# Two gated cross-attention layers and a routed expert layer, with residuals

A Trainium2 kernel in raw Bass, and a series of changes to it. Each change is traced through the code, then its result is given.

Each attention layer first loads its weights in 16 pieces through staging slots in `ptm`. The scalar engine writes a scaled fp16 high half of each piece and the vector engine writes the fp16 remainder; in the second layer the tensor engine first transposes each piece into a bank of `ps_ring`. `batch_block` then runs attention for one batch entry, with scores in `ps_ring`, transposed probabilities in `pt` and head groups alternating between two banks of `ps_pv`, and it also prepares keys, values and queries for the next entry. The expert layer splits expert weights in pairs and accumulates mixed products into `acc`. Named semaphores order the engines throughout, and `clear` is called between phases to reset them.

## The inputs

The reference program's inputs, by name, type and shape:

~~~text
x: float32 [8, 224, 512]
ctx_1024: float32 [8, 750, 512]
mask_SxS2_ff1: float32 [224, 750]
mask_BxSxS2_if1: int32 [8, 224, 750]
g_xattn: float32 [2]
g_ffn: float32 [2]
L0_xattn_Wq: float32 [16, 512, 64]
L0_xattn_bq: float32 [16, 64]
L0_xattn_Wk: float32 [16, 512, 64]
L0_xattn_bk: float32 [16, 64]
L0_xattn_Wv: float32 [16, 512, 64]
L0_xattn_bv: float32 [16, 64]
L0_xattn_Wo: float32 [1024, 512]
L0_xattn_bo: float32 [512]
L0_ffn_attn_mask: bool [2048, 2048]
L0_ffn_Wg: float32 [512, 16]
L0_ffn_Wq: float32 [16, 512, 64]
L0_ffn_bq: float32 [16, 64]
L0_ffn_Wkv: float32 [16, 512, 128]
L0_ffn_bkv: float32 [16, 128]
L0_ffn_Wo: float32 [16, 64, 512]
L0_ffn_bo: float32 [512]
L0_ffn_ln_g: float32 [512]
L0_ffn_ln_b: float32 [512]
L1_xattn_Wq: float32 [512, 512]
L1_xattn_bq: float32 [512]
L1_xattn_Wk: float32 [512, 512]
L1_xattn_bk: float32 [512]
L1_xattn_Wv: float32 [512, 512]
L1_xattn_bv: float32 [512]
L1_xattn_Wo: float32 [512, 512]
L1_xattn_bo: float32 [512]
L1_ffn_router_w: float32 [8, 512]
L1_ffn_expert_weights: float32 [8, 512, 512]
~~~

## The kernel

This version passes the check below. Parts that the changes do not touch are left out, as marked.

~~~python
import concourse.bass as bass
from concourse import mybir
from contextlib import ExitStack
F32 = mybir.dt.float32
F16 = mybir.dt.float16
I32 = mybir.dt.int32
U32 = mybir.dt.uint32
ALU = mybir.AluOpType
ACT = mybir.ActivationFunctionType
AX = mybir.AxisListType
B, S, D = 8, 224, 512
M = 750
H = 16
P = 128
ST, NT = 112, 2
MP, MT = 125, 6
MC = M // 2
KT = D // P
NE = 8
TT = B * S // P
WSCALE = 64.0
EPS = 1e-5
LOW = 3.0e38
class Layer:
    def __init__(self, index, head_dim):
        self.index = index
        self.dh = head_dim
        self.width = H * head_dim
        self.tiles = self.width // P
        self.group = P // head_dim
        self.vchunks = self.width // 512
        self.per_group = self.group * NT
        self.units = H * NT
        self.jobs = [("ctxT", t) for t in range(MT)]
        self.jobs += [("key", j) for j in range(2 * self.tiles)]
        self.jobs += [("value", j) for j in range(MT * self.vchunks)]
        self.jobs += [("xT", t) for t in range(NT)]
        self.jobs += [("query", j) for j in range(self.tiles)]
def flamingo(nc, a, out):
    with ExitStack() as whole:
        def sb(name, shape, dt=F32, ctx=whole):
            return ctx.enter_context(nc.sbuf_tensor(name, shape, dt))
        ps_ring = whole.enter_context(nc.psum_tensor("ps_ring", [P, 4, 512], F32))
        ps_tr = whole.enter_context(nc.psum_tensor("ps_tr", [P, 2, 512], F32))
        ps_pv = whole.enter_context(nc.psum_tensor("ps_pv", [P, 2, 512], F32))
        ident = sb("ident", [P, P])
        gates = sb("gates", [P, 4])
        minus_half = sb("minus_half", [P, 1])
        x_after0 = nc.dram_tensor("x_after0", (B, S, D), F32, kind="Internal").ap()
        x_after1 = nc.dram_tensor("x_after1", (B, S, D), F32, kind="Internal").ap()
        names = ["consts0", "consts1", "gates_loaded"]
        with Sems(nc, names) as s:
            with nc.Block() as block:
                @block.gpsimd
                def _(pool):
                    nc.gpsimd.memset(ident[:, :], 0.0).then_inc(s["consts0"], 1)
                    nc.gpsimd.memset(minus_half[:, :], -0.5).then_inc(s["consts1"], 1)
                    pool.wait_ge(s["consts0"], 1)
                    nc.gpsimd.affine_select(out=ident[:, :], in_=ident[:, :], compare_op=ALU.not_equal, fill=1.0,
                                            base=0, pattern=[[-1, P]], channel_multiplier=1).then_inc(s["consts1"], 1)
                @block.scalar
                def _(act):
                    act.dma_start(gates[:, 0:2], a["g_xattn"].partition_broadcast(P)).then_inc(s["gates_loaded"], 16)
                    act.dma_start(gates[:, 2:4], a["g_ffn"].partition_broadcast(P)).then_inc(s["gates_loaded"], 16)
                    act.wait_ge(s["gates_loaded"], 32)
                    nc.scalar.activation(gates[:, :], gates[:, :], ACT.Tanh).then_inc(s["consts1"], 1)
            clear(nc, s)
        shared = dict(ident=ident, gates=gates, minus_half=minus_half, ps_ring=ps_ring, ps_tr=ps_tr, ps_pv=ps_pv)
        attention_layer(nc, a, shared, Layer(0, 64), a["x"], x_after0)
        attention_layer(nc, a, shared, Layer(1, 32), x_after0, x_after1)
        expert_layer(nc, a, shared, x_after1, out)
class Sems:
    def __init__(self, nc, names):
        self.nc, self.names, self.stack = nc, names, ExitStack()
    def __enter__(self):
        return {n: self.stack.enter_context(self.nc.semaphore(n)) for n in self.names}
    def __exit__(self, *exc):
        return self.stack.__exit__(*exc)
def clear(nc, sems):
    with nc.Block() as block:
        @block.sync
        def _(sp):
            for x in sems.values():
                sp.sem_clear(x)
def attention_layer(nc, a, shared, L, x_in, x_out):
    ident, gates, minus_half = shared["ident"], shared["gates"], shared["minus_half"]
    ps_ring, ps_tr, ps_pv = shared["ps_ring"], shared["ps_tr"], shared["ps_pv"]
    T, G, DH, U, PG = L.tiles, L.group, L.dh, L.units, L.per_group
    first = L.index == 0
    p = f"L{L.index}_"
    w = {n: a[f"L{L.index}_xattn_{n}"] for n in ("Wq", "Wk", "Wv", "Wo", "bq", "bk", "bv", "bo")}
    gate_attn = gates[:, L.index:L.index + 1]
    with ExitStack() as ctx:
        def sb(name, shape, dt=F32):
            return ctx.enter_context(nc.sbuf_tensor(p + name, shape, dt))
        wh = {n: sb(n + "h", [P, KT, L.width], F16) for n in ("Wq", "Wk", "Wv")}
        wl = {n: sb(n + "l", [P, KT, L.width], F16) for n in ("Wq", "Wk", "Wv")}
        wh["Wo"], wl["Wo"] = sb("Woh", [P, T, D], F16), sb("Wol", [P, T, D], F16)
        bq, bk, bv = sb("bq", [P, T]), sb("bk", [P, T]), sb("bv", [P, T])
        bo = sb("bo", [ST, D])
        gate_out = sb("gate_out", [P, 1])
        sel = sb("sel", [H, T, P])
        khi, klo = sb("khi", [P, T, M], F16), sb("klo", [P, T, M], F16)
        v = sb("v", [MP, MT, L.width])
        qhi, qlo = sb("qhi", [P, H, S], F16), sb("qlo", [P, H, S], F16)
        q32 = sb("q32", [P, 2, S])
        negmask = sb("negmask", [ST, NT, M])
        mask_int = None if first else sb("mask_int", [ST, NT, M], I32)
        xq = sb("xq", [ST, NT, D])
        xr = sb("xr", [ST, NT, D])
        xT_hi, xT_lo = sb("xThi", [P, KT, S], F16), sb("xTlo", [P, KT, S], F16)
        scratch = sb("scratch", [ST, D])
        slots = sb("slots", [P, MT * D])
        ctx_stage = slots[0:MP, :].rearrange("p (t d) -> p t d", t=MT)
        ptm = sb("ptm", [P, 2 * MT * G * S])
        pt = ptm[0:MP, :].rearrange("p (b t g n) -> p b t g n", b=2, t=MT, g=G)
        half16 = ptm[:, :].bitcast(F16)
        o0 = KT * M
        cT_hi = half16[:, 0:o0].rearrange("p (t m) -> p t m", t=KT)
        cT_lo = half16[:, o0:2 * o0].rearrange("p (t m) -> p t m", t=KT)
        o1 = 2 * o0
        o2 = o1 + T * S
        ao_hi = half16[:, o1:o2].rearrange("p (j n) -> p j n", j=T)
        ao_lo = half16[:, o2:o2 + T * S].rearrange("p (j n) -> p j n", j=T)
        ao = sb("ao", [P, T, S])
        mins = sb("mins", [ST, U])
        sums = sb("sums", [ST, NT, H])
        rsum = sb("rsum", [ST, NT, H])
        rT = sb("rT", [H, S])
        stats = sb("stats", [ST, 3, NT, 6])
        mv = sb("mv", [ST, 3, NT, 2])
        rstd = sb("rstd", [ST, 3, NT, 2])
        ln_g = sb("ln_g", [ST, D]) if first else None
        ln_b = sb("ln_b", [ST, D]) if first else None
        def slot(u):
            return slots[0:ST, (u % 4) * M:(u % 4 + 1) * M]
        NS = 5
        piece_size = KT * L.width // 4
        staged = ptm[:, 0:NS * piece_size].rearrange("p (t n) -> p t n", t=NS)
        pieces = [(n, i) for n in ("Wk", "Wv", "Wq", "Wo") for i in range(4)]
        names = [f"piece{i}" for i in range(NS)] + ["piece_tr", "piece_hi", "piece_lo", "small", "sel_steps",
                                                    "zeroed", "scaled", "bo_loaded", "mask_done"]
        def piece_slot(i):
            return staged[:, i % NS, :]
        def piece_of(dst, n, i):
            if first and n == "Wo":
                return dst[n][:, i * T // 4:(i + 1) * T // 4, :]
            if first:
                return dst[n][:, i, :].rearrange("p (a n) -> p a n", a=1)
            return dst[n][:, :, i * P:(i + 1) * P]
        with Sems(nc, names) as s:
            with nc.Block() as block:
                @block.sync
                def _(sp):
                    for c, (n, i) in enumerate(pieces):
                        if c >= NS:
                            if first:
                                sp.wait_ge(s["piece_lo"], c - NS + 1)
                            else:
                                sp.wait_ge(s["piece_tr"], c - NS + 1)
                        dst = piece_slot(c)
                        loaded = s[f"piece{c % NS}"]
                        if not first:
                            sp.dma_start(dst, w[n][i * P:(i + 1) * P, :]).then_inc(loaded, 16)
                        elif n != "Wo":
                            sp.dma_start(dst.rearrange("p (h e) -> p h e", h=H),
                                         w[n][:, i * P:(i + 1) * P, :].rearrange("h d e -> d h e")).then_inc(loaded, 16)
                        else:
                            wo = w["Wo"].rearrange("(e j g) n -> g e j n", j=T, g=G)
                            for g in range(G):
                                sp.dma_start(dst.rearrange("p (j n) -> p j n", j=2)[g * DH:(g + 1) * DH, :, :],
                                             wo[g, :, 2 * i:2 * i + 2, :]).then_inc(loaded, 16)
                @block.scalar
                def _(act):
                    act.dma_start(bq[:, :], flat(w["bq"]).rearrange("(j p) -> p j", p=P),
                                  allow_slow_non_contiguous=True).then_inc(s["small"], 16)
                    act.dma_start(bk[:, :], flat(w["bk"]).rearrange("(j p) -> p j", p=P),
                                  allow_slow_non_contiguous=True).then_inc(s["small"], 16)
                    act.dma_start(bv[:, :], flat(w["bv"]).rearrange("(j p) -> p j", p=P),
                                  allow_slow_non_contiguous=True).then_inc(s["small"], 16)
                    act.dma_start(bo[:, :], w["bo"].partition_broadcast(ST)).then_inc(s["small"], 16)
                    if first:
                        act.dma_start(ln_g[:, :], a["L0_ffn_ln_g"].partition_broadcast(ST)).then_inc(s["small"], 16)
                        act.dma_start(ln_b[:, :], a["L0_ffn_ln_b"].partition_broadcast(ST)).then_inc(s["small"], 16)
                        act.dma_start(negmask[:, :, :], a["mask_SxS2_ff1"].rearrange("(t p) m -> p t m", p=ST))\
                           .then_inc(s["small"], 16)
                    for c, (n, i) in enumerate(pieces):
                        if first:
                            act.wait_ge(s[f"piece{c % NS}"], piece_arrivals(pieces, c, NS, first, G))
                            src = piece_slot(c).rearrange("p (a n) -> p a n", a=T // 4 if n == "Wo" else 1)
                        else:
                            act.wait_ge(s["piece_tr"], c + 1)
                            src = ps_ring[:, c % 4, :].rearrange("p (t n) -> p t n", t=KT)
                        nc.scalar.activation(piece_of(wh, n, i), src, ACT.Copy, scale=WSCALE).then_inc(s["piece_hi"], 1)
                @block.tensor
                def _(pe):
                    if first:
                        return
                    for c, (n, i) in enumerate(pieces):
                        pe.wait_ge(s[f"piece{c % NS}"], piece_arrivals(pieces, c, NS, first, G))
                        if c >= 4:
                            pe.wait_ge(s["piece_lo"], c - 3)
                        for t in range(KT):
                            last = nc.tensor.transpose(ps_ring[:, c % 4, t * P:(t + 1) * P],
                                                       piece_slot(c)[:, t * P:(t + 1) * P], ident[:, :])
                        last.then_inc(s["piece_tr"], 1)
                @block.vector
                def _(dve):
                    dve.wait_ge(s["small"], 16 * (7 if first else 4))
                    nc.vector.tensor_scalar(bq[:, :], bq[:, :], WSCALE, None, ALU.mult).then_inc(s["scaled"], 1)
                    nc.vector.tensor_scalar(bk[:, :], bk[:, :], WSCALE, None, ALU.mult).then_inc(s["scaled"], 1)
                    nc.vector.tensor_scalar(bo[:, :], bo[:, :], WSCALE, None, ALU.mult).then_inc(s["scaled"], 1)
                    nc.vector.tensor_scalar(gate_out[:, :], gate_attn, 1.0 / WSCALE, None, ALU.mult)\
                      .then_inc(s["scaled"], 1)
                    if first:
                        nc.vector.tensor_scalar(negmask[:, :, :], negmask[:, :, :], -1.0, -1.0e10 * WSCALE,
                                                ALU.add, ALU.mult).then_inc(s["scaled"], 1)
                    for c, (n, i) in enumerate(pieces):
                        dve.wait_ge(s["piece_hi"], c + 1)
                        if first:
                            src = piece_slot(c).rearrange("p (a n) -> p a n", a=T // 4 if n == "Wo" else 1)
                        else:
                            src = ps_ring[:, c % 4, :].rearrange("p (t n) -> p t n", t=KT)
                        nc.vector.scalar_tensor_tensor(out=piece_of(wl, n, i), in0=src, scalar=WSCALE,
                                                       in1=piece_of(wh, n, i), op0=ALU.mult, op1=ALU.subtract)\
                          .then_inc(s["piece_lo"], 1)
                @block.gpsimd
                def _(pool):
                    nc.gpsimd.memset(qhi[:, :, :], 0.0).then_inc(s["zeroed"], 1)
                    nc.gpsimd.memset(qlo[:, :, :], 0.0).then_inc(s["zeroed"], 1)
                    nc.gpsimd.memset(sel[:, :, :], 1.0).then_inc(s["sel_steps"], 1)
                    pool.wait_ge(s["sel_steps"], 1)
                    nc.gpsimd.affine_select(out=sel[:, :, :], in_=sel[:, :, :], compare_op=ALU.is_ge, fill=0.0,
                                            base=0, pattern=[[P, T], [1, P]], channel_multiplier=-DH)\
                      .then_inc(s["sel_steps"], 1)
                    pool.wait_ge(s["sel_steps"], 2)
                    nc.gpsimd.affine_select(out=sel[:, :, :], in_=sel[:, :, :], compare_op=ALU.is_ge, fill=0.0,
                                            base=DH - 1, pattern=[[-P, T], [-1, P]], channel_multiplier=DH)\
                      .then_inc(s["sel_steps"], 1)
            clear(nc, s)
        names = ["res_loaded", "xq_loaded", "ctx_loaded0", "ctx_loaded1", "ctx_loaded2", "mask_loaded", "mask_ready", "scores_ready", "ttr_done",
                 "exp_done", "tr_a", "tr_b", "pt_a", "pt_b", "pv_ready", "pv_saved", "rsum_done", "rT_ready",
                 "rT_saved", "bc_ready", "norm_done", "ao_hi_done", "ao_lo_done", "o_ready", "res_added",
                 "x_stats", "x_mv", "xn_pool", "xn_done", "f_stats", "f_mv", "fin_pool", "fin_step", "x_ready",
                 "stored", "ring_full", "hi_done", "ring_free", "q_hi_done", "q_lo_done"]
        def batch_block(s, cur, nxt):
            attn, kv = cur is not None, nxt is not None
            jobs = L.jobs
            with nc.Block() as block:
                @block.sync
                def _(sp):
                    if attn:
                        sp.dma_start(xr[:, :, :], x_in[cur].rearrange("(t p) d -> p t d", p=ST))\
                          .then_inc(s["res_loaded"], 16)
                    if kv:
                        sp.dma_start(xq[:, :, :], x_in[nxt].rearrange("(t p) d -> p t d", p=ST))\
                          .then_inc(s["xq_loaded"], 16)
                        if not first:
                            sp.dma_start(mask_int[:, :, :],
                                         a["mask_BxSxS2_if1"][nxt].rearrange("(t p) m -> p t m", p=ST))\
                              .then_inc(s["mask_loaded"], 16)
                        if attn:
                            sp.wait_ge(s["tr_b"], U)
                        src = a["ctx_1024"][nxt].rearrange("(t p) d -> p t d", p=MP)
                        for t in range(0, MT, 2):
                            sp.dma_start(ctx_stage[0:112, t:t + 2, :], src[0:112, t:t + 2, :])\
                              .then_inc(s[f"ctx_loaded{t // 2}"], 16)
                            sp.dma_start(ctx_stage[112:MP, t:t + 2, :], src[112:MP, t:t + 2, :])\
                              .then_inc(s[f"ctx_loaded{t // 2}"], 16)
                    if attn:
                        sp.wait_ge(s["x_ready"], NT)
                        sp.dma_start(x_out[cur].rearrange("(t p) d -> p t d", p=ST), xr[:, :, :])\
                          .then_inc(s["stored"], 16)
                        sp.wait_ge(s["stored"], 16)
                @block.tensor
                def _(pe):
                    def scores(u):
# ... lines 278 to 280 left out
                        for c in range(2):
                            o = ps_ring[0:ST, 2 * (u % 2) + c, 0:MC]
                            q_hi, q_lo = (x[:, h, nt * ST:(nt + 1) * ST] for x in (qhi, qlo))
                            k_hi, k_lo = (x[:, h // G, c * MC:(c + 1) * MC] for x in (khi, klo))
                            nc.tensor.matmul(o, q_hi, k_hi, start=True, stop=False)
                            nc.tensor.matmul(o, q_hi, k_lo, start=False, stop=False)
                            last = nc.tensor.matmul(o, q_lo, k_hi, start=False, stop=True)
                        last.then_inc(s["scores_ready"], 1)
                    def transposes(u):
                        pe.wait_ge(s["exp_done"], u + 1)
                        for half, (ready, saved) in enumerate((("tr_a", "pt_a"), ("tr_b", "pt_b"))):
                            if u >= 1:
                                pe.wait_ge(s[saved], u)
                            for t in range(3):
                                m = 3 * half + t
                                last = nc.tensor.transpose(ps_tr[0:MP, half, t * ST:(t + 1) * ST],
                                                           slot(u)[:, m * MP:(m + 1) * MP], ident[0:ST, 0:ST])
                            last.then_inc(s[ready], 1)
                    def values(g, k):
                        if k == 0:
                            pe.wait_ge(s["pt_a"], PG * (g + 1))
                            pe.wait_ge(s["pt_b"], PG * (g + 1))
                            if g >= 2:
                                pe.wait_ge(s["pv_saved"], g - 1)
                        for i in range(3 * k, 3 * k + 3):
                            m, b = i // G, i % G
                            h = g * G + b
                            last = nc.tensor.matmul(ps_pv[b * DH:(b + 1) * DH, g % 2, 0:S],
                                                    v[:, m, h * DH:(h + 1) * DH], pt[:, g % 2, m, b, :],
                                                    start=(m == 0), stop=(m == MT - 1),
                                                    tile_position=(0, b * DH), skip_group_check=True)
                        if k == PG - 1:
                            last.then_inc(s["pv_ready"], 1)
                    if attn:
                        for step in range(U + 2 + PG):
# ... lines 316 to 322 left out
                        pe.wait_ge(s["rsum_done"], 1)
                        pe.wait_ge(s["pv_saved"], T - 1)
                        for nt in range(NT):
                            last = nc.tensor.transpose(ps_pv[0:H, 0, nt * ST:(nt + 1) * ST], rsum[:, nt, :],
# ... lines 327 to 351 left out
                    for r, (kind, j) in enumerate(jobs):
# ... lines 353 to 365 left out
                        elif kind == "key":
                            if j == 0:
                                pe.wait_ge(s["ring_free"], MT)
                            e, c = j // 2, j % 2
                            for t in range(KT):
# ... lines 371 to 394 left out
                def _(act):
                    if attn:
                        for step in range(U + 2):
                            if step >= 2:
# ... lines 399 to 401 left out
                                if u % PG == 0 and g >= 2:
                                    act.wait_ge(s["pv_ready"], g - 1)
                                nc.scalar.activation(
                                    pt[:, g % 2, 0:3, head_of(u, G) % G, tile_of(u, G) * ST:(tile_of(u, G) + 1) * ST],
# ... lines 406 to 420 left out
                    for r, (kind, j) in enumerate(jobs):
                        if kind == "value":
                            continue
                        if kind == "query":
# ... lines 425 to 428 left out
                            last.then_inc(s["q_hi_done"], 1)
                            continue
                        act.wait_ge(s["ring_full"], r + 1)
                        o = ps_ring[:, r % 4, :]
                        if kind == "ctxT":
                            nc.scalar.activation(cT_hi[:, :, j * MP:(j + 1) * MP],
                                                 o[:, 0:KT * MP].rearrange("p (t n) -> p t n", t=KT), ACT.Copy)\
                                .then_inc(s["hi_done"], 1)
                        elif kind == "xT":
                            nc.scalar.activation(xT_hi[:, :, j * ST:(j + 1) * ST],
                                                 o[:, 0:KT * ST].rearrange("p (t n) -> p t n", t=KT), ACT.Copy)\
                                .then_inc(s["hi_done"], 1)
                        else:
                            e, c = j // 2, j % 2
                            nc.scalar.activation(khi[:, e, c * MC:(c + 1) * MC], o[:, 0:MC], ACT.Identity,
                                                 bias=bk[:, e:e + 1]).then_inc(s["hi_done"], 1)
                @block.vector
                def _(dve):
                    def norm_stats(which, x, nt, done, step):
                        nc.vector.bn_stats(stats[:, which, nt, :], x).then_inc(s[done + "_stats"], 1)
                        dve.wait_ge(s[done + "_stats"], step)
                        nc.vector.bn_aggr(mv[:, which, nt, :], stats[:, which, nt, :]).then_inc(s[done + "_mv"], 1)
                    def residual(nt):
                        dve.wait_ge(s["o_ready"], nt + 1)
                        if nt == 0:
                            dve.wait_ge(s["res_loaded"], 16)
                        else:
                            dve.wait_ge(s["res_added"], 2 * nt)
                        nc.vector.tensor_tensor(scratch[:, :], ps_tr[0:ST, nt, :], bo[:, :], ALU.add)\
# ... lines 458 to 462 left out
                        last.then_inc(s["res_added"], 1)
                        if first:
                            dve.wait_ge(s["res_added"], 2 * nt + 2)
                            norm_stats(1, xr[:, nt, :], nt, "f", nt + 1)
                    def second_norm(nt):
                        dve.wait_ge(s["fin_step"], nt + 1)
                        norm_stats(2, fin_tmp(nt), nt, "f", NT + nt + 1)
                    if attn:
                        for step in range(U + 3 + PG):
                            if step < U:
                                u = step
                                dve.wait_ge(s["scores_ready"], u + 1)
                                if u >= 4:
                                    dve.wait_ge(s["tr_b"], u - 3)
                                nc.vector.tensor_tensor_reduce(
# ... lines 478 to 481 left out
                                    accum_out=mins[:, u:u + 1]).then_inc(s["ttr_done"], 1)
                            if 0 <= step - 2 < U:
                                u = step - 2
                                g = u // PG
                                dve.wait_ge(s["tr_b"], u + 1)
                                if u % PG == 0 and g >= 2:
                                    dve.wait_ge(s["pv_ready"], g - 1)
                                nc.vector.tensor_copy(
                                    pt[:, g % 2, 3:6, head_of(u, G) % G, tile_of(u, G) * ST:(tile_of(u, G) + 1) * ST],
                                    ps_tr[0:MP, 1, 0:3 * ST].rearrange("p (t n) -> p t n", t=3))\
                                    .then_inc(s["pt_b"], 1)
                            if kv and step in (4, 5):
                                if step == 4:
                                    dve.wait_ge(s["xq_loaded"], 16)
                                norm_stats(0, xq[:, step - 4, :], step - 4, "x", step - 3)
                            if step == U + 2:
                                dve.wait_ge(s["exp_done"], U)
                                nc.vector.reciprocal(rsum[:, :, :], sums[:, :, :]).then_inc(s["rsum_done"], 1)
                            g, k = divmod(step - 3 - PG, PG)
                            if g >= 0 and k == PG - 1 or step == U + 2 + PG:
                                g = T - 1 if step == U + 2 + PG else g
                                dve.wait_ge(s["pv_ready"], g + 1)
                                nc.vector.tensor_copy(ao[:, g, :], ps_pv[:, g % 2, 0:S])\
                                  .then_inc(s["pv_saved"], 1)
                        dve.wait_ge(s["rT_ready"], 1)
                        nc.vector.tensor_scalar(rT[:, :], ps_pv[0:H, 0, 0:S], 1.0 / WSCALE, None, ALU.mult)\
                          .then_inc(s["rT_saved"], 1)
                        dve.wait_ge(s["pv_saved"], T)
                        for q in range(T // 2):
                            dve.wait_ge(s["bc_ready"], q + 1)
                            two = ao[:, 2 * q:2 * q + 2, :]
                            nc.vector.tensor_tensor(two, two,
                                                    ps_ring[:, q, 0:2 * S].rearrange("p (j n) -> p j n", j=2),
                                                    ALU.mult).then_inc(s["norm_done"], 1)
                        for j in range(T):
                            dve.wait_ge(s["ao_hi_done"], j + 1)
                            nc.vector.scalar_tensor_tensor(out=ao_lo[:, j, :], in0=ao[:, j, :], scalar=bv[:, j:j + 1],
                                                           in1=ao_hi[:, j, :], op0=ALU.add, op1=ALU.subtract)\
                              .then_inc(s["ao_lo_done"], 1)
                    elif kv:
                        dve.wait_ge(s["xq_loaded"], 16)
                        for nt in range(NT):
                            norm_stats(0, xq[:, nt, :], nt, "x", nt + 1)
                    if not kv:
                        for nt in range(NT):
                            residual(nt)
                        if first:
                            for nt in range(NT):
                                second_norm(nt)
                        return
                    his = 0
                    for r, (kind, j) in enumerate(jobs):
                        o = ps_ring[:, r % 4, :]
                        if kind in ("ctxT", "xT"):
                            his += 1
                            dve.wait_ge(s["hi_done"], his)
                            n = MP if kind == "ctxT" else ST
                            hi, lo = (cT_hi, cT_lo) if kind == "ctxT" else (xT_hi, xT_lo)
                            nc.vector.tensor_tensor(lo[:, :, j * n:(j + 1) * n],
                                                    o[:, 0:KT * n].rearrange("p (t n) -> p t n", t=KT),
                                                    hi[:, :, j * n:(j + 1) * n], ALU.subtract)\
                              .then_inc(s["ring_free"], 1)
                        elif kind == "key":
# ... lines 545 to 547 left out
                            cols = slice(c * MC, (c + 1) * MC)
                            nc.vector.scalar_tensor_tensor(out=klo[:, e, cols], in0=o[:, 0:MC], scalar=bk[:, e:e + 1],
                                                           in1=khi[:, e, cols], op0=ALU.add, op1=ALU.subtract)\
                              .then_inc(s["ring_free"], 1)
                            if attn and j < NT:
                                residual(j)
                            if attn and first and 4 <= j < 4 + NT:
                                second_norm(j - 4)
                        elif kind == "value":
                            dve.wait_ge(s["ring_full"], r + 1)
                            m, c = j // L.vchunks, j % L.vchunks
                            nc.vector.tensor_copy(v[:, m, c * 512:(c + 1) * 512], o[0:MP, :])\
                              .then_inc(s["ring_free"], 1)
                        else:
                            dve.wait_ge(s["ring_full"], r + 1)
                            nc.vector.tensor_scalar(q32[:, j % 2, :], o[:, 0:S], bq[:, j:j + 1],
# ... lines 564 to 572 left out
                def _(pool):
                    def standardise(out_, in_, which, nt, done, step, count):
                        pool.wait_ge(s[done[0]], step)
                        var, mean = mv[:, which, nt, 1:2], mv[:, which, nt, 0:1]
                        r, nm = rstd[:, which, nt, 0:1], rstd[:, which, nt, 1:2]
                        nc.gpsimd.tensor_scalar(r, var, EPS, None, ALU.add).then_inc(s[done[1]], 1)
                        nc.gpsimd.tensor_scalar(nm, mean, -1.0, None, ALU.mult).then_inc(s[done[1]], 1)
                        pool.wait_ge(s[done[1]], 3 * count + 2)
                        nc.gpsimd.tensor_tensor(r, r, minus_half[0:ST, :], op=ALU.pow).then_inc(s[done[1]], 1)
                        pool.wait_ge(s[done[1]], 3 * count + 3)
                        return nc.gpsimd.tensor_scalar(out_, in_, nm, r, ALU.add, ALU.mult)
                    if kv:
                        for nt in range(NT):
                            standardise(xq[:, nt, :], xq[:, nt, :], 0, nt, ("x_mv", "xn_pool"), nt + 1, nt)\
                                .then_inc(s["xn_done"], 1)
                        if not first:
                            pool.wait_ge(s["mask_loaded"], 16)
                            if attn:
# ... lines 591 to 616 left out
        def fin_tmp(nt):
            return fin[:, nt, :]
# ... lines 619 to 626 left out
def flat(x):
    return x if len(x.shape) == 1 else x.rearrange("h e -> (h e)")
def head_of(u, group):
    return u // (2 * group) * group + u % group
def tile_of(u, group):
    return u // group % 2
def piece_arrivals(pieces, c, ring, first, group):
    return 16 * sum(group if first and n == "Wo" else 1
                    for k, (n, _) in enumerate(pieces[:c + 1]) if k % ring == c % ring)
def expert_layer(nc, a, shared, x_in, out):
# ... lines 637 to 642 left out
    with ExitStack() as ctx:
        def sb(name, shape, dt=F32):
            return ctx.enter_context(nc.sbuf_tensor("E_" + name, shape, dt))
# ... lines 646 to 668 left out
        with Sems(nc, names) as s:
            with nc.Block() as block:
                @block.sync
                def _(sp):
                    sp.dma_start(router[:, :], a["L1_ffn_router_w"]).then_inc(s["router_loaded"], 16)
                    half = TT // 2
                    sp.dma_start(acc[:, 0:half, :], x_tiles[:, 0:half, :]).then_inc(s["x_loaded0"], 16)
                    sp.dma_start(acc[:, half:TT, :], x_tiles[:, half:TT, :]).then_inc(s["x_loaded1"], 16)
                    sp.dma_start(stage[:, 0, :, :], experts[0].rearrange("(t p) n -> p t n", p=P))\
                      .then_inc(s["stage0"], 16)
                    sp.dma_start(stage[:, 1, :, :], experts[1].rearrange("(t p) n -> p t n", p=P))\
                      .then_inc(s["stage1"], 16)
                @block.gpsimd
                def _(pool):
                    nc.gpsimd.iota(expert_no[:, :], pattern=[[1, NE]], base=0, channel_multiplier=0,
                                   allow_small_or_imprecise_dtypes=True).then_inc(s["made"], 1)
                    for t in range(TT):
                        pool.wait_ge(s["mv_done"], t + 1)
                        r, nm = rstd[:, t, 0:1], rstd[:, t, 1:2]
                        nc.gpsimd.tensor_scalar(r, mv[:, t, 1:2], EPS, None, ALU.add).then_inc(s["std_steps"], 1)
                        nc.gpsimd.tensor_scalar(nm, mv[:, t, 0:1], -1.0, None, ALU.mult).then_inc(s["std_steps"], 1)
                        pool.wait_ge(s["std_steps"], 3 * t + 2)
                        nc.gpsimd.tensor_tensor(r, r, minus_half[:, :], op=ALU.pow).then_inc(s["std_steps"], 1)
                        pool.wait_ge(s["std_steps"], 3 * t + 3)
                        if t >= 2:
                            pool.wait_ge(s["tr_ready"], t - 1)
                        nc.gpsimd.tensor_scalar(xn[:, t % 2, :], acc[:, t, :], nm, r, ALU.add, ALU.mult)\
                          .then_inc(s["xn_done"], 1)
# ... lines 697 to 727 left out
                def _(act):
                    act.wait_ge(s["rT_ready"], 1)
                    nc.scalar.activation(r_hi[:, :, :], ps_pv[:, 1, 0:KT * NE].rearrange("p (k e) -> p k e", k=KT),
                                         ACT.Copy, scale=WSCALE).then_inc(s["r_hi_done"], 1)
                    for t in range(TT):
                        act.wait_ge(s["tr_ready"], t + 1)
                        nc.scalar.activation(xT_hi[:, t, :, :],
                                             ps_ring[:, t % 4, :].rearrange("p (k n) -> p k n", k=KT), ACT.Copy)\
                            .then_inc(s["hi_done"], 1)
                    for e in range(2):
                        act.wait_ge(s[f"stage{e}"], 16)
                        nc.scalar.activation(w_hi[:, e, :, :], stage[:, e, :, :], ACT.Copy, scale=WSCALE)\
                            .then_inc(s["w_hi_done"], 1)
                    act.wait_ge(s["probs_in"], 1)
                    nc.scalar.activation(probs[:, :, :], probs[:, :, :], ACT.Exp).then_inc(s["exp_done"], 1)
                @block.vector
                def _(dve):
                    steps = [0]
                    def done(instruction):
                        steps[0] += 1
                        instruction.then_inc(s["step"], 1)
                        dve.wait_ge(s["step"], steps[0])
                    done(nc.vector.tensor_scalar(gate_w[:, :], gate, 1.0 / WSCALE, None, ALU.mult))
                    dve.wait_ge(s["r_hi_done"], 1)
# ... lines 752 to 812 left out
        def expert_pair(s, pair, last_pair):
            banks = 4
            with nc.Block() as block:
                @block.sync
                def _(sp):
                    if not last_pair:
                        sp.wait_ge(s["w_lo_done"], 1)
                        sp.dma_start(stage[:, 0, :, :], experts[2 * pair + 2].rearrange("(t p) n -> p t n", p=P))\
                          .then_inc(s["stage_even"], 16)
                        sp.dma_start(stage[:, 1, :, :], experts[2 * pair + 3].rearrange("(t p) n -> p t n", p=P))\
                          .then_inc(s["stage_odd"], 16)
                        sp.wait_ge(s["stage_odd"], 16)
                    else:
                        for t in range(TT):
                            sp.wait_ge(s["acc_done"], TT + t + 1)
                            sp.dma_start(out_tiles[:, t, :], acc[:, t, :]).then_inc(s["stored"], 16)
                        sp.wait_ge(s["stored"], 16 * TT)
                @block.scalar
                def _(act):
                    nc.scalar.activation(w_hi[:, 1, :, :], stage[:, 1, :, :], ACT.Copy, scale=WSCALE)\
                        .then_inc(s["w_hi_done"], 1)
                    if not last_pair:
                        act.wait_ge(s["stage_even"], 16)
                        act.wait_ge(s["out_ready"], TT)
                        nc.scalar.activation(w_hi[:, 0, :, :], stage[:, 0, :, :], ACT.Copy, scale=WSCALE)\
                            .then_inc(s["w_hi_done"], 1)
                @block.tensor
                def _(pe):
                    for e in range(2):
                        if e == 1:
                            pe.wait_ge(s["w_lo_done"], 1)
                        for t in range(TT):
                            n = e * TT + t
                            o = ps_ring[:, n % banks, :]
                            if n >= banks:
                                pe.wait_ge(s["acc_done"], n - banks + 1)
                            for k in range(KT):
                                nc.tensor.matmul(o, xT_hi[:, t, k, :], w_hi[:, e, k, :], start=(k == 0), stop=False)
                                nc.tensor.matmul(o, xT_hi[:, t, k, :], w_lo[:, e, k, :], start=False, stop=False)
                                last = nc.tensor.matmul(o, xT_lo[:, t, k, :], w_hi[:, e, k, :], start=False,
                                                        stop=(k == KT - 1))
                            last.then_inc(s["out_ready"], 1)
                @block.vector
                def _(dve):
                    def split(e, count):
                        dve.wait_ge(s["w_hi_done"], count)
                        nc.vector.scalar_tensor_tensor(out=w_lo[:, e, :, :], in0=stage[:, e, :, :], scalar=WSCALE,
                                                       in1=w_hi[:, e, :, :], op0=ALU.mult, op1=ALU.subtract)\
                          .then_inc(s["w_lo_done"], 1)
                    nc.vector.tensor_copy(mix_now[:, :, :], mix[:, :, bass.ds(pair * 2, 2)] if not last_pair
                                          else mix[:, :, 2 * pair:2 * pair + 2]).then_inc(s["mix_ready"], 1)
                    dve.wait_ge(s["mix_ready"], 1)
                    for n in range(2 * TT):
                        e, t = divmod(n, TT)
                        if n == 1:
                            split(1, 1)
                        if n == TT + 4 and not last_pair:
                            split(0, 2)
                        dve.wait_ge(s["out_ready"], n + 1)
                        if e:
                            dve.wait_ge(s["acc_done"], t + 1)
                        nc.vector.scalar_tensor_tensor(out=acc[:, t, :], in0=ps_ring[:, n % banks, :],
                                                       scalar=mix_now[:, t, e:e + 1], in1=acc[:, t, :],
                                                       op0=ALU.mult, op1=ALU.add).then_inc(s["acc_done"], 1)
# ... lines 877 to 883 left out
_INS = ["x", "ctx_1024", "mask_SxS2_ff1", "mask_BxSxS2_if1", "g_xattn", "g_ffn",
# ... lines 885 to 888 left out
def kernel(**inputs):
# ... lines 890 to 895 left out
    for name in _INS:
        array = _np.ascontiguousarray(inputs[name])
        arrays[f"in_{name}_dram"] = array
        args[name] = nc.dram_tensor(f"in_{name}_dram", array.shape, _mybir.dt.from_np(array.dtype),
                                    kind="ExternalInput").ap()
    out = nc.dram_tensor("out_0_dram", (B, S, D), F32, kind="ExternalOutput").ap()
# ... lines 902 to 905 left out
~~~

## The check

Each version is built for the chip and then run in the instruction-level simulator with its race detector on. The run must end, and the outputs must be finite and agree with the reference within bounds. A version can fail by a data race (a PSUM bank conflict among them), a semaphore race, a deadlock, NaN or inf, wrong values, a read of memory that it has not written, or a refusal by the build. The simulator fills memory that was never written with NaN and refuses most reads of bytes that still belong to an earlier tile.

## Change 1, to the kernel above

~~~diff
--- before.py
+++ after.py
@@ -21,6 +21,8 @@
 WSCALE = 64.0
 EPS = 1e-5
 LOW = 3.0e38
+def ctx_transposes_before_keys():
+    return MT
 class Layer:
     def __init__(self, index, head_dim):
         self.index = index
@@ -134,27 +136,32 @@
         ln_b = sb("ln_b", [ST, D]) if first else None
         def slot(u):
             return slots[0:ST, (u % 4) * M:(u % 4 + 1) * M]
-        NS = 5
-        piece_size = KT * L.width // 4
-        staged = ptm[:, 0:NS * piece_size].rearrange("p (t n) -> p t n", t=NS)
+        NS = MT
         pieces = [(n, i) for n in ("Wk", "Wv", "Wq", "Wo") for i in range(4)]
         names = [f"piece{i}" for i in range(NS)] + ["piece_tr", "piece_hi", "piece_lo", "small", "sel_steps",
                                                     "zeroed", "scaled", "bo_loaded", "mask_done"]
         def piece_slot(i):
-            return staged[:, i % NS, :]
+            if first:
+                return vst[:, i % NS, :]
+            return vst[:, i % NS, 0:D]
         def piece_of(dst, n, i):
-            if first and n == "Wo":
+            if n == "Wo":
                 return dst[n][:, i * T // 4:(i + 1) * T // 4, :]
             if first:
                 return dst[n][:, i, :].rearrange("p (a n) -> p a n", a=1)
             return dst[n][:, :, i * P:(i + 1) * P]
+        stage_ctx = ExitStack()
+        vst = ptm[:, 0:NS * (512 if not first else 0)].rearrange("p (t n) -> p t n", t=NS) if not first else None
+        if first:
+            NS = 5
+            vst = ptm[:, 0:NS * 1024].rearrange("p (t n) -> p t n", t=NS)
         with Sems(nc, names) as s:
             with nc.Block() as block:
                 @block.sync
                 def _(sp):
                     for c, (n, i) in enumerate(pieces):
                         if c >= NS:
-                            if first:
+                            if first or pieces[c - NS][0] == "Wo":
                                 sp.wait_ge(s["piece_lo"], c - NS + 1)
                             else:
                                 sp.wait_ge(s["piece_tr"], c - NS + 1)
@@ -185,7 +192,7 @@
                         act.dma_start(negmask[:, :, :], a["mask_SxS2_ff1"].rearrange("(t p) m -> p t m", p=ST))\
                            .then_inc(s["small"], 16)
                     for c, (n, i) in enumerate(pieces):
-                        if first:
+                        if first or n == "Wo":
                             act.wait_ge(s[f"piece{c % NS}"], piece_arrivals(pieces, c, NS, first, G))
                             src = piece_slot(c).rearrange("p (a n) -> p a n", a=T // 4 if n == "Wo" else 1)
                         else:
@@ -197,6 +204,8 @@
                     if first:
                         return
                     for c, (n, i) in enumerate(pieces):
+                        if n == "Wo":
+                            continue
                         pe.wait_ge(s[f"piece{c % NS}"], piece_arrivals(pieces, c, NS, first, G))
                         if c >= 4:
                             pe.wait_ge(s["piece_lo"], c - 3)
@@ -217,7 +226,7 @@
                                                 ALU.add, ALU.mult).then_inc(s["scaled"], 1)
                     for c, (n, i) in enumerate(pieces):
                         dve.wait_ge(s["piece_hi"], c + 1)
-                        if first:
+                        if first or n == "Wo":
                             src = piece_slot(c).rearrange("p (a n) -> p a n", a=T // 4 if n == "Wo" else 1)
                         else:
                             src = ps_ring[:, c % 4, :].rearrange("p (t n) -> p t n", t=KT)
~~~

The change gives the second layer six staging slots in `ptm` and splits its `Wo` pieces straight from staging, without a transpose on the tensor engine. Two things are to be checked: whether `Woh` and `Wol` receive `Wo` in the orientation that the second layer's output projection needs, and whether every wait on `piece_tr` and `piece_lo` counts only pieces that increment them.

In the second layer `T` and `KT` are both 4, and `sp.dma_start(dst, w[n][i * P:(i + 1) * P, :])` still puts 128 rows of `Wo` on the partitions of a slot. In the kernel above four transposes followed, so `Woh[p, t, i * P + n]` held 64 times `Wo[i * P + n, t * P + p]`. Now the scalar engine copies the slot into `dst[n][:, i * T // 4:(i + 1) * T // 4, :]`, which is `[:, i:i + 1, :]`, so `Woh[p, i, n]` holds 64 times `Wo[i * P + p, n]`. `Wol` is the remainder of that same arrangement. Source and destination are both [128, 1, 512], so nothing refuses the copy, yet the pair is the transpose of what it was, and the diff alters no reader of it.

`piece_tr` is incremented for pieces 0 to 11, 12 times. The sync engine asks for at most 15 - 6 + 1 = 10 and the scalar engine for at most 12. The tensor engine asks for `piece_lo` up to 8 of 16. Every wait is met, so the run ends with the second layer's output projection using a transposed matrix.

Verdict: it gives wrong values.

Result: the version gave wrong values.

~~~text
output 0 (8, 224, 512): relative error 1.001e+00 (under 2e-2 is asked for); farthest at (4, 177, 29): -2.0920896530151367 for 1.4449164867401123
~~~

## Change 2, to the kernel above

~~~diff
--- before.py
+++ after.py
@@ -21,6 +21,8 @@
 WSCALE = 64.0
 EPS = 1e-5
 LOW = 3.0e38
+def ctx_transposes_before_keys():
+    return MT
 class Layer:
     def __init__(self, index, head_dim):
         self.index = index
@@ -134,27 +136,32 @@
         ln_b = sb("ln_b", [ST, D]) if first else None
         def slot(u):
             return slots[0:ST, (u % 4) * M:(u % 4 + 1) * M]
-        NS = 5
-        piece_size = KT * L.width // 4
-        staged = ptm[:, 0:NS * piece_size].rearrange("p (t n) -> p t n", t=NS)
+        NS = MT
         pieces = [(n, i) for n in ("Wk", "Wv", "Wq", "Wo") for i in range(4)]
         names = [f"piece{i}" for i in range(NS)] + ["piece_tr", "piece_hi", "piece_lo", "small", "sel_steps",
                                                     "zeroed", "scaled", "bo_loaded", "mask_done"]
         def piece_slot(i):
-            return staged[:, i % NS, :]
+            if first:
+                return vst[:, i % NS, :]
+            return vst[:, i % NS, 0:D]
         def piece_of(dst, n, i):
             if first and n == "Wo":
                 return dst[n][:, i * T // 4:(i + 1) * T // 4, :]
             if first:
                 return dst[n][:, i, :].rearrange("p (a n) -> p a n", a=1)
             return dst[n][:, :, i * P:(i + 1) * P]
+        stage_ctx = ExitStack()
+        vst = ptm[:, 0:NS * (512 if not first else 0)].rearrange("p (t n) -> p t n", t=NS) if not first else None
+        if first:
+            NS = 5
+            vst = ptm[:, 0:NS * 1024].rearrange("p (t n) -> p t n", t=NS)
         with Sems(nc, names) as s:
             with nc.Block() as block:
                 @block.sync
                 def _(sp):
                     for c, (n, i) in enumerate(pieces):
                         if c >= NS:
-                            if first:
+                            if first or pieces[c - NS][0] == "Wo":
                                 sp.wait_ge(s["piece_lo"], c - NS + 1)
                             else:
                                 sp.wait_ge(s["piece_tr"], c - NS + 1)
~~~

The change stages weight pieces through `vst`, a view of `ptm` with six slots in the second layer and five in the first, and adds a `Wo` case to the sync engine's reuse wait. Two things are to be checked: whether all engines use the same `NS` for slots, `piece` semaphores and `piece_arrivals`, and whether each slot's previous piece has been fully read before its reload.

`NS = MT` gives 6, and `names` then holds `piece0` to `piece5`. In the first layer `NS = 5` follows before the block opens. `piece_slot` and the engine functions read `NS` from the enclosing function when they run, so all of them, and every `piece_arrivals` call, use 5 in the first layer and 6 in the second; `piece5` is merely unused in the first. The slots fit in `ptm`: 5 * 1024 = 5120 of 5376 elements, and 6 * 512 = 3072 of 10752. Slot widths of 1024 and 512 equal one piece.

In the second layer only the transposes read a slot. The reload of piece `c` waits for `piece_tr` at `c - 5`, set by the last transpose of piece `c - 6`; the Trainium skill, page "TensorE: Matmul & The Clock Gate", says matmuls complete in program order. The `Wo` case looks at pieces 0 to 9, and `Wo` begins at 12, so it never applies there.

In the first layer the reload waits for `piece_lo` at `c - 4`. The vector engine read that slot after `piece_hi`, so both readers are finished. The largest counts, 10 and 11, lie below 16.

Verdict: it passes the check.

Result: the version passed the check.

## Change 3, on top of change 2

~~~diff
--- before.py
+++ after.py
@@ -161,7 +161,7 @@
                 def _(sp):
                     for c, (n, i) in enumerate(pieces):
                         if c >= NS:
-                            if first or pieces[c - NS][0] == "Wo":
+                            if first:
                                 sp.wait_ge(s["piece_lo"], c - NS + 1)
                             else:
                                 sp.wait_ge(s["piece_tr"], c - NS + 1)
@@ -224,7 +224,7 @@
                                                 ALU.add, ALU.mult).then_inc(s["scaled"], 1)
                     for c, (n, i) in enumerate(pieces):
                         dve.wait_ge(s["piece_hi"], c + 1)
-                        if first:
+                        if first or n == "Wo":
                             src = piece_slot(c).rearrange("p (a n) -> p a n", a=T // 4 if n == "Wo" else 1)
                         else:
                             src = ps_ring[:, c % 4, :].rearrange("p (t n) -> p t n", t=KT)
~~~

The change returns the second layer's slot-reuse wait to `piece_tr` and makes the vector engine read `Wo` pieces from `piece_slot(c)` when forming the low halves. Two things are to be checked: whether `piece_slot(c)` still holds piece `c` when the vector engine reads it, and whether that view matches `piece_of(wh, n, i)` and `piece_of(wl, n, i)` in shape and element order.

`Wo` is pieces 12 to 15, in slots 0 to 3 of six, and the last load is piece 15, so no later load touches those slots. The vector engine waits for `piece_hi` at `c + 1`; the scalar engine raised it after `piece_tr` at `c + 1`, and the tensor engine raised that after the piece's arrival. The slot still holds piece `c`.

The slot has rows of `Wo` on partitions: viewed with `a` = 1 it is [128, 1, 512], and its element `t * P + n` on partition `p` is `Wo[i * P + p, t * P + n]`. The scalar engine still fills `piece_of(wh, n, i)`, a [128, 4, 128] view, from the transposed bank, with 64 times `Wo[i * P + n, t * P + p]`. Both have 512 elements per partition, but in different orders.

The low half is thus 64 times one element minus the high half of another. Added to the high half it gives back the untransposed element, which is the wanted one only where `n` equals `p`. The low half is about as large as the high half, and the second layer's output projection is wrong.

Verdict: it gives wrong values.

Result: the version gave wrong values.

~~~text
output 0 (8, 224, 512): relative error 9.977e-01 (under 2e-2 is asked for); farthest at (6, 105, 163): 3.0057904720306396 for -1.4171615839004517
~~~
